# First expert tile's activation, gating and split moved from the start of the expert stage into the tail of the attention stage, with the scratch buffers placed over dead attention tensors

A Trainium2 kernel in raw Bass, reviewed for correctness before it was run.

## The reference

~~~python
import numpy as np
import jax
import jax.numpy as jnp
def _softmax(x, axis=-1):
    return jax.nn.softmax(x, axis=axis)
def _gelu(x):
    return jax.nn.gelu(x, approximate=True)
def _silu(x):
    return jax.nn.silu(x)
def _sigmoid(x):
    return jax.nn.sigmoid(x)
def _layernorm(x, axis=-1, eps=1e-05):
    m = jnp.mean(x, axis=axis, keepdims=True)
    v = jnp.var(x, axis=axis, keepdims=True)
    return (x - m) / jnp.sqrt(v + eps)
def _scatter_add(tgt, idx, src, axis=0):
    return tgt.at[idx].add(src)
def _segment_sum(src, seg, n):
    return jax.ops.segment_sum(src, seg, n)
kernel_name = 'mk_prb_d1_jaxref_r8_18aa20'
def setup_inputs(seed: int=0):
    np.random.seed(seed)
    _w = jnp.asarray
    def _L0_attn_setup():
        import jax, jax.numpy as jnp
        import numpy as np
        B, T, C = (4, 128, 256)
        H, DN, DR = (16, 128, 64)
        D = DN + DR
        Q_RANK, KV_RANK = (192, 64)
        ROPE_BASE = 10000.0
        def rope_cos_sin(seq_len, dim, dtype=jnp.float32):
            inv_freq = 1.0 / ROPE_BASE ** (jnp.arange(0, dim, 2, dtype=jnp.float32) / dim)
            t = jnp.arange(seq_len, dtype=jnp.float32)
            freqs = jnp.outer(t, inv_freq)
            return (jnp.cos(freqs).astype(dtype), jnp.sin(freqs).astype(dtype))
        def apply_rope(x, cos, sin):
            x1 = x[..., 0::2]
            x2 = x[..., 1::2]
            c = cos[None, :, None, :]
            s = sin[None, :, None, :]
            o1 = x1 * c - x2 * s
            o2 = x1 * s + x2 * c
            return jnp.stack([o1, o2], axis=-1).reshape(x.shape)
        key = jax.random.key(seed)
        ks = jax.random.split(key, 9)
        def g(k, shape, scale):
            return jax.random.normal(k, shape, dtype=jnp.float32) * scale
        return {'x': g(ks[0], (B, T, C), 1.0), 'wq_down': g(ks[1], (C, Q_RANK), C ** (-0.5)), 'wq_nope': g(ks[2], (Q_RANK, H * DN), Q_RANK ** (-0.5)), 'wq_rope': g(ks[3], (Q_RANK, H * DR), Q_RANK ** (-0.5)), 'wkv_down': g(ks[4], (C, KV_RANK), C ** (-0.5)), 'wv_up': g(ks[5], (KV_RANK, H * D), KV_RANK ** (-0.5)), 'wk_nope': g(ks[6], (KV_RANK, H * DN), KV_RANK ** (-0.5)), 'wk_rope': g(ks[7], (KV_RANK, H * DR), KV_RANK ** (-0.5)), 'wo': g(ks[8], (H * D, C), (H * D) ** (-0.5))}
    _L0_attn_in = _L0_attn_setup()
    def _L0_ffn_setup():
        import jax, jax.numpy as jnp
        import numpy as np
        TOP_K = 8
        def _masked_routing(router_logits):
            T, E = router_logits.shape
            sel_w, sel_e = jax.lax.top_k(router_logits, TOP_K)
            sel_w = jax.nn.softmax(sel_w.astype(jnp.float32), axis=1)
            rows = jnp.arange(T)[:, None]
            masked = jnp.zeros((T, E), dtype=jnp.float32).at[rows, sel_e].set(sel_w)
            count = jnp.zeros((E,), dtype=jnp.int32).at[sel_e.reshape(-1)].add(1)
            return (masked, count)
        key = jax.random.key(seed)
        k1, k2, k3, k4, k5 = jax.random.split(key, 5)
        B, S, H, E, I = (1, 256, 256, 32, 96)
        return {'hidden_states': jax.random.normal(k1, (B, S, H), dtype=jnp.float32), 'gate_w': jax.random.normal(k2, (E, H), dtype=jnp.float32) * H ** (-0.5), 'w_gate_proj': jax.random.normal(k3, (E, I, H), dtype=jnp.float32) * H ** (-0.5), 'w_up_proj': jax.random.normal(k4, (E, I, H), dtype=jnp.float32) * H ** (-0.5), 'w_down_proj': jax.random.normal(k5, (E, H, I), dtype=jnp.float32) * I ** (-0.5)}
    _L0_ffn_in = _L0_ffn_setup()
    _d = {'L0_attn_x': _L0_attn_in['x'], 'L0_attn_wq_down': _L0_attn_in['wq_down'], 'L0_attn_wq_nope': _L0_attn_in['wq_nope'], 'L0_attn_wq_rope': _L0_attn_in['wq_rope'], 'L0_attn_wkv_down': _L0_attn_in['wkv_down'], 'L0_attn_wv_up': _L0_attn_in['wv_up'], 'L0_attn_wk_nope': _L0_attn_in['wk_nope'], 'L0_attn_wk_rope': _L0_attn_in['wk_rope'], 'L0_attn_wo': _L0_attn_in['wo'], 'L0_ffn_gate_w': _L0_ffn_in['gate_w'], 'L0_ffn_w_gate_proj': _L0_ffn_in['w_gate_proj'], 'L0_ffn_w_up_proj': _L0_ffn_in['w_up_proj'], 'L0_ffn_w_down_proj': _L0_ffn_in['w_down_proj']}
    _x0 = _d['L0_attn_x']
    _d['L0_attn_x'] = jax.random.normal(jax.random.fold_in(jax.random.key(seed), 1), (2, 1024, 256), dtype=_x0.dtype)
    del _x0
    return _d
def reference(L0_attn_x, L0_attn_wq_down, L0_attn_wq_nope, L0_attn_wq_rope, L0_attn_wkv_down, L0_attn_wv_up, L0_attn_wk_nope, L0_attn_wk_rope, L0_attn_wo, L0_ffn_gate_w, L0_ffn_w_gate_proj, L0_ffn_w_up_proj, L0_ffn_w_down_proj):
    def _L0_attn_ref(x, wq_down, wq_nope, wq_rope, wkv_down, wv_up, wk_nope, wk_rope, wo):
        import jax, jax.numpy as jnp
        import numpy as np
        B, T, C = (4, 128, 256)
        H, DN, DR = (16, 128, 64)
        D = DN + DR
        Q_RANK, KV_RANK = (192, 64)
        ROPE_BASE = 10000.0
        def rope_cos_sin(seq_len, dim, dtype=jnp.float32):
            inv_freq = 1.0 / ROPE_BASE ** (jnp.arange(0, dim, 2, dtype=jnp.float32) / dim)
            t = jnp.arange(seq_len, dtype=jnp.float32)
            freqs = jnp.outer(t, inv_freq)
            return (jnp.cos(freqs).astype(dtype), jnp.sin(freqs).astype(dtype))
        def apply_rope(x, cos, sin):
            x1 = x[..., 0::2]
            x2 = x[..., 1::2]
            c = cos[None, :, None, :]
            s = sin[None, :, None, :]
            o1 = x1 * c - x2 * s
            o2 = x1 * s + x2 * c
            return jnp.stack([o1, o2], axis=-1).reshape(x.shape)
        b, t, c = x.shape
        q_latent = x @ wq_down
        kv_latent = x @ wkv_down
        q_c = (q_latent @ wq_nope).reshape(b, t, H, DN)
        q_r = (q_latent @ wq_rope).reshape(b, t, H, DR)
        v = (kv_latent @ wv_up).reshape(b, t, H, D)
        k_c = (kv_latent @ wk_nope).reshape(b, t, H, DN)
        k_r = (kv_latent @ wk_rope).reshape(b, t, H, DR)
        cos, sin = rope_cos_sin(t, DR, x.dtype)
        q_r = apply_rope(q_r, cos, sin)
        k_r = apply_rope(k_r, cos, sin)
        q = jnp.concatenate([q_c, q_r], axis=-1)
        k = jnp.concatenate([k_c, k_r], axis=-1)
        scale = 1.0 / D ** 0.5
        scores = jnp.einsum('bthd,bshd->bhts', q, k) * scale
        causal = jnp.tril(jnp.ones((t, t), dtype=bool))
        scores = jnp.where(causal[None, None], scores, jnp.finfo(scores.dtype).min)
        probs = jax.nn.softmax(scores, axis=-1)
        out = jnp.einsum('bhts,bshd->bthd', probs, v).reshape(b, t, H * D)
        return out @ wo
    def _L0_ffn_ref(hidden_states, gate_w, w_gate_proj, w_up_proj, w_down_proj):
        import jax, jax.numpy as jnp
        import numpy as np
        TOP_K = 8
        def _masked_routing(router_logits):
            T, E = router_logits.shape
            sel_w, sel_e = jax.lax.top_k(router_logits, TOP_K)
            sel_w = jax.nn.softmax(sel_w.astype(jnp.float32), axis=1)
            rows = jnp.arange(T)[:, None]
            masked = jnp.zeros((T, E), dtype=jnp.float32).at[rows, sel_e].set(sel_w)
            count = jnp.zeros((E,), dtype=jnp.int32).at[sel_e.reshape(-1)].add(1)
            return (masked, count)
        B, S, H = hidden_states.shape
        x = hidden_states.reshape(-1, H)
        router_logits = x @ gate_w.T
        masked_w, _count = _masked_routing(router_logits)
        g = jnp.einsum('th,eih->tei', x, w_gate_proj)
        u = jnp.einsum('th,eih->tei', x, w_up_proj)
        h = jax.nn.silu(g) * u
        h = h * masked_w[:, :, None]
        out = jnp.einsum('tei,ehi->th', h, w_down_proj)
        return out.reshape(B, S, H)
    x = L0_attn_x
    xn = _layernorm(x, axis=-1)
    x = x + _L0_attn_ref(xn, L0_attn_wq_down, L0_attn_wq_nope, L0_attn_wq_rope, L0_attn_wkv_down, L0_attn_wv_up, L0_attn_wk_nope, L0_attn_wk_rope, L0_attn_wo) + _L0_ffn_ref(xn, L0_ffn_gate_w, L0_ffn_w_gate_proj, L0_ffn_w_up_proj, L0_ffn_w_down_proj)
    return x
_drawn_inputs = setup_inputs
def setup_inputs(seed=0):
    import zlib
    import numpy as np
    out = dict(_drawn_inputs(seed))
    spreads = {}
    factors = {}
    for name, (base, spread) in spreads.items():
        noise = np.random.default_rng([zlib.crc32(name.encode()), seed]).standard_normal(out[name].shape)
        drawn = base * np.exp(spread * noise) if base else spread * noise
        out[name] = jnp.asarray(drawn.astype(out[name].dtype))
    for name, factor in factors.items():
        out[name] = (out[name] * factor).astype(out[name].dtype)
    return out
~~~

## The kernel before

This version passed the check below.

Parts that the change does not touch are left out, as marked.

~~~python
import numpy as np
import concourse.bass as bass
import concourse.mybir as mybir
from contextlib import ExitStack
F32 = mybir.dt.float32
F32R = mybir.dt.float32r
ALU = mybir.AluOpType
ACT = mybir.ActivationFunctionType
AXX, AXXY = mybir.AxisListType.X, mybir.AxisListType.XY
B, T, C = 2, 1024, 256
N = B * T
H, DN, DR = 16, 128, 64
D = DN + DR
QR, KVR = 192, 64
E, I, TOPK = 32, 96, 8
P = 128
NT = N // P
CH = 512
NCH = N // CH
TPC = CH // P
PAIRS = H // 2
SCALE = 1.0 / D ** 0.5
EPS = 1e-5
MASKED = -float(2 ** 120)
IT = E * I // P
PAIRSWAP = [x ^ 1 for x in range(32)]
# ... lines 27 to 29 left out
def tensors(nc, ctx, specs):
    return [ctx.enter_context(nc.sbuf_tensor(name, shape, dt)) for name, shape, dt in specs]
# ... lines 32 to 39 left out
def prepare(nc, d, keep):
    ctx = ExitStack()
    with ctx:
# ... lines 43 to 49 left out
        ps_t = [[ctx.enter_context(nc.psum_tensor(f"ps_t{h}{k}", [P, CH], F32)) for k in range(2)] for h in range(2)]
        ps_l = [ctx.enter_context(nc.psum_tensor(f"ps_l{k}", [P, CH], F32)) for k in range(3)]
        ps_n = ctx.enter_context(nc.psum_tensor("ps_n", [P, CH], F32))
        sem = lambda name: ctx.enter_context(nc.semaphore(name))
# ... lines 54 to 242 left out
        def _(pe):
            pe.wait_ge(ident_loaded, 16)
            def turn(g):
                ge(pe, xT_ready, 2 * (g - 1))
                for j in range(TPC):
                    t = g * TPC + j
                    pe.wait_ge(normed, t + 1)
                    for k in range(2):
                        nc.tensor.transpose(ps_t[g % 2][k][:, j * P:(j + 1) * P], xn[:, t, k * P:(k + 1) * P], ident[:, :]).then_inc(transposed, 1)
            def latents(g):
                s = slice(g * CH, (g + 1) * CH)
# ... lines 254 to 290 left out
            pe.wait_ge(a_first_loaded, 16)
            fold_nope(nc, keep["raw_a"], ps_t[0][0]).then_inc(folded, 1)
            latents(2)
            turn(3)
# ... lines 295 to 298 left out
ROUND = 1024
UNITS = ROUND // CH
SLOTS = 3
UP_AT, DOWN_AT, TW = C, 2 * C, 3 * C
TURN_EXPERTS = SLOTS * P // I
assert TURN_EXPERTS * I == SLOTS * P and IT % SLOTS == 0
def gate_or_up(nc, keep, out, q, tokens, w0):
    whi, wlo, xhi, xlo = keep["whi"][q], keep["wlo"][q], keep["xhi"], keep["xlo"]
    for k in range(2):
# ... lines 308 to 317 left out
ROUTED = 16 * 2
TILES = T // P
PROLOGUE = ["QR0", "KR0", "QL0", "QR1", "KR1", "QL1"]
STAGE = ["QR0", "Lp", "KR0", "QL0", "QR1", "KR1", "Yp0", "Yp1", "L0", "B", "QL1", "WA", "Y0", "Y1"]
TURNS = {"QR0": "W0", "KR0": "W1", "QL0": "W2", "QR1": "W3"}
SPARE = {"Lp": 0, "QR1": 0, "W3": 0, "KR0": 1, "KR1": 1, "W1": 1}
# ... lines 324 to 336 left out
FIRST, LATER, LAST = misc_order(first=True), misc_order(), misc_order(last=True)
AFTER_FIRST = len(PROLOGUE) + len(FIRST)
BEFORE_LAST = AFTER_FIRST + len(LATER) * (PAIRS - 2)
# ... lines 340 to 372 left out
TURNS_PER_S = turns_before(TILES)
U = 2 * TILES
# ... lines 375 to 378 left out
def attend(nc, d, keep):
    ctx = ExitStack()
    with ctx:
        khi, klo, kvn = keep["khi"], keep["klo"], keep["kvn"]
        qhi, qlo = ([keep[f"q{w}0"], [ctx.enter_context(nc.sbuf_tensor(f"q{w}1{e}", [P, T], F32R)) for e in range(2)]] for w in ("hi", "lo"))
# ... lines 384 to 394 left out
        prob = [[ctx.enter_context(nc.sbuf_tensor(f"prob{par}{e}", [P, (TILES - 1 + par) * P], F32)) for e in range(2)] for par in range(2)]
        pt = [ctx.enter_context(nc.sbuf_tensor(f"pt{par}", [P, 2, TILES - 1 + par, P], F32)) for par in range(2)]
        nm, lsum, linv = tensors(nc, ctx, [("nm", [P, 2], F32), ("lsum", [P, 2, TPC, 2], F32), ("linv", [P, 2, TPC, 2], F32)])
        yacc = keep["yacc"]
        bank = lambda name: ctx.enter_context(nc.psum_tensor(name, [P, CH], F32))
# ... lines 400 to 407 left out
        sem = lambda name: ctx.enter_context(nc.semaphore(name))
# ... lines 409 to 445 left out
        def _(sp):
# ... lines 447 to 453 left out
            sp.wait_ge(rope_sum, 4 * B * PAIRS)
            sp.dma_start(keep["xtf"][:, :, :], d["xT"][:, :, 0:ROUND]).then_inc(keep["xT_loaded"], 16)
            sp.wait_ge(a_split, 4 * PAIRS)
            sp.wait_ge(rope_in, 8 * B * PAIRS)
            for q in range(2):
                sp.dma_start(keep["raw"][q], d["e"][q]).then_inc(keep["w_loaded"][q], 16)
            sp.wait_ge(w_rows, NCH)
            for r in range(N // ROUND):
                sp.dma_start(d["wT"][r * E:(r + 1) * E, :], wst[:, r * ROUND:(r + 1) * ROUND]).then_inc(w_stored, 16)
            sp.dma_start(d["wT"][N // ROUND * E:, :], wst[0:TURN_EXPERTS, 0:ROUND]).then_inc(w_stored, 16)
            sp.wait_ge(w_stored, 16 * (N // ROUND + 1))
            load_routing(sp, d, keep["routing"][0], 0, 0, keep["routing_loaded"][0])
            sp.wait_ge(keep["xT_loaded"], 16)
            for q in range(2):
                sp.wait_ge(keep["w_loaded"][q], 16)
            sp.wait_ge(keep["routing_loaded"][0], ROUTED)
        @block.tensor
        def _(pe):
# ... lines 472 to 665 left out
            values(s, 1, t - 1)
            pe.wait_ge(keep["x_lo"], 2)
            pe.wait_ge(keep["expert_lo"], 1)
            pe.wait_ge(exp_done, s * U + 2 * t + 1)
            gate_or_up(nc, keep, ps_s[0][:, 0, :], 0, slice(0, CH), 0).then_inc(keep["gate_ready"], 1)
            for g in range(2):
                turn(s, t, 1, g)
            pe.wait_ge(widened, s * 2 + 2)
            pe.wait_ge(y_added, s * 4 + 2)
            spread(ps_x).then_inc(misc_ready, 1)
            gate_or_up(nc, keep, ps_s[0][:, 1, :], 0, slice(0, CH), UP_AT).then_inc(keep["up_ready"], 1)
            values(s, 1, t)
            gate_or_up(nc, keep, ps_s[1][:, 0, :], 0, slice(CH, 2 * CH), 0).then_inc(keep["gate_ready"], 1)
            gate_or_up(nc, keep, ps_s[1][:, 1, :], 0, slice(CH, 2 * CH), UP_AT).then_inc(keep["up_ready"], 1)
            pe.wait_ge(olo_done, 2 * s + 2)
            for m, out in enumerate((ps_x, ps_t[0])):
                out_products(out, m).then_inc(misc_ready, 1)
        @block.scalar
        def _(act):
# ... lines 685 to 698 left out
            def take_turned(s, t, e, g):
# ... lines 700 to 703 left out
                nc.scalar.activation(pt[t % 2][:, e, blocks[0]:blocks[-1] + 1, :].rearrange("p j q -> p (j q)"),
                                     ps_t[0][:, 0:len(blocks) * P], ACT.Copy).then_inc(copied[0], 1)
            def widen(s, c):
                act.wait_ge(linv_done, s * 2 + c + 1)
                ge(act, on_done, s * 2 + c)
                nc.scalar.activation(rec[:, :].rearrange("p (n o) -> p n o", o=64),
                                     linv[:, c, :, :].rearrange("p t (e o) -> p (t e) o", o=1).broadcast_to([P, 2 * TPC, 64]),
                                     ACT.Copy).then_inc(widened, 1)
            def take_reciprocals(n, ps):
                act.wait_ge(misc_ready, n + 1)
                nc.scalar.activation(rec[:, :], ps[:, :], ACT.Copy).then_inc(rec_copied, 1)
            def latent_hi(i, b, c, to_b):
                act.wait_ge(misc_ready, misc(i, b, f"QL{c}") + 1)
                ps = bank_of(b, f"QL{c}")
                cs = slice(c * CH, (c + 1) * CH)
                nc.scalar.activation(qhi[to_b][1][0:64, cs], ps[0:64, :], ACT.Copy).then_inc(hi_done, 1)
                nc.scalar.activation(qhi[to_b][0][64:P, cs], ps[64:P, :], ACT.Copy).then_inc(hi_done, 1)
            def rope_hi(s, c, to_b, which=(0, 1)):
                cs = slice(c * CH, (c + 1) * CH)
                for k in which:
                    g, to = 2 * c + k, khi if k else qhi
                    act.wait_ge(rope_sum, s * 4 + g + 1)
                    nc.scalar.activation(to[to_b][0][0:64, cs], t1[0:64, g, :], ACT.Copy).then_inc(hi_done, 1)
                    nc.scalar.activation(to[to_b][1][64:P, cs], t1[64:P, g, :], ACT.Copy).then_inc(hi_done, 1)
            def out_hi(s, c, last_y):
                act.wait_ge(on_done, s * 2 + c + 1)
                if last_y is not None:
                    act.wait_ge(misc_ready, last_y + 1)
                nc.scalar.activation(ohi[:, :], on[:, :], ACT.Copy).then_inc(ohi_done, 1)
            def store_turned(i, b, g):
                act.wait_ge(misc_ready, misc(i, b, f"W{g}") + 1)
                act.wait_ge(rope_lo, 8 * B * PAIRS)
                nc.scalar.activation(wst[:, g * CH:(g + 1) * CH], bank_of(b, f"W{g}")[0:E, :], ACT.Copy).then_inc(w_rows, 1)
            def body(i):
                for b in range(B):
# ... lines 739 to 741 left out
                    for t in range(TILES):
# ... lines 743 to 781 left out
                        if not more and t in (4, 5):
                            act.wait_ge(keep["xT_loaded"], 16)
                            nc.scalar.activation(keep["xhi"][t - 4][:, 0:ROUND], keep["xtf"][:, t - 4, :], ACT.Copy).then_inc(keep["x_hi"], 1)
                        if not more and t == TPC + 2:
                            act.wait_ge(keep["w_loaded"][0], 16)
                            nc.scalar.activation(keep["whi"][0], keep["raw"][0], ACT.Copy).then_inc(keep["expert_hi"], 1)
                        if t == TILES - 1 and is_first(i) and b == 0:
                            act.wait_ge(route_step, NT + 1)
                            nc.scalar.activation(shifted[:, :, :], shifted[:, :, :], ACT.Exp).then_inc(route_exp, 1)
            latent_hi(0, None, 1, 0)
            pairs_loop(act, body)
            s, t = 2 * PAIRS - 1, TILES - 1
            take_turned(s, t, 0, 0)
            widen(s, 1)
            take_turned(s, t, 1, 0)
            take_reciprocals(BEFORE_LAST + len(LAST), ps_x)
            out_hi(s, 1, BEFORE_LAST + len(LAST) - 1)
        @block.vector
        def _(dve):
            def rope_products(i, b, name, s):
                c = int(name[2])
                g = 2 * c + (name[0] == "K")
                ps = bank_of(b, name)
                ge(dve, rope_lo, (s - 1) * 8 + 2 * g + 2)
                dve.wait_ge(misc_ready, misc(i, b, name) + 1)
                nc.vector.tensor_tensor(t1[:, g, :], ps[:, :], cosv[:, c * CH:(c + 1) * CH], ALU.mult).then_inc(rope_in, 1)
                nc.vector.stream_shuffle(sh[:, g, :], ps[:, :], PAIRSWAP).then_inc(rope_in, 1)
            def latent_low(i, b, c, s, to_b):
                ps = bank_of(b, f"QL{c}")
                cs = slice(c * CH, (c + 1) * CH)
                dve.wait_ge(hi_done, s * 12 + 6 * c + 2)
                nc.vector.tensor_tensor(qlo[to_b][1][0:64, cs], ps[0:64, :], qhi[to_b][1][0:64, cs].bitcast(F32),
                                        ALU.subtract).then_inc(latent_lo, 1)
                nc.vector.tensor_tensor(qlo[to_b][0][64:P, cs], ps[64:P, :], qhi[to_b][0][64:P, cs].bitcast(F32),
                                        ALU.subtract).then_inc(latent_lo, 1)
            def split_a(i, b, p):
                dve.wait_ge(misc_ready, misc(i, b, "WA") + 1)
                nc.vector.tensor_copy(lhi[:, :], ps_x[:, 0:256]).then_inc(a_split, 1)
                dve.wait_ge(a_split, p * 4 + 1)
                nc.vector.tensor_tensor(llo[:, :], ps_x[:, 0:256], lhi[:, :].bitcast(F32), ALU.subtract).then_inc(a_split, 1)
                ge(dve, a_loaded, p * 16)
                nc.vector.tensor_copy(rhi[:, :], raw_a[:, 640:1024]).then_inc(a_split, 1)
                dve.wait_ge(a_split, p * 4 + 3)
                nc.vector.tensor_tensor(rlo[:, :], raw_a[:, 640:1024], rhi[:, :].bitcast(F32), ALU.subtract).then_inc(a_split, 1)
            def split_b(i, b):
                dve.wait_ge(misc_ready, misc(i, b, "B") + 1)
                nc.vector.tensor_copy(bhi[:, :], ps_x[:, 0:256]).then_inc(b_split, 1)
                dve.wait_ge(b_split, i * 2 + 1)
                nc.vector.tensor_tensor(blo[:, :], ps_x[:, 0:256], bhi[:, :].bitcast(F32), ALU.subtract).then_inc(b_split, 1)
            def maximum(s, t, e):
                halves = halves_of(t)
# ... lines 833 to 837 left out
            def take_turned(s, t, e, g):
# ... lines 839 to 842 left out
                nc.vector.tensor_copy(pt[t % 2][:, e, blocks[0]:blocks[-1] + 1, :].rearrange("p j q -> p (j q)"),
                                      ps_t[1][:, 0:len(blocks) * P]).then_inc(copied[1], 1)
            def invert(s, c):
                dve.wait_ge(exp_done, s * U + (c + 1) * 2 * TPC)
                ge(dve, rec_copied, s * 2 + c - 1)
                nc.vector.reciprocal(linv[:, c, :, :], lsum[:, c, :, :]).then_inc(linv_done, 1)
            def normalise(s, c):
                dve.wait_ge(rec_copied, s * 2 + c + 1)
                dve.wait_ge(pv_done, 2 * (s * TILES + (c + 1) * TPC))
                ge(dve, olo_done, s * 2 + c)
                nc.vector.tensor_tensor(on[:, :], ps_o[:, :], rec[:, :], ALU.mult).then_inc(on_done, 1)
            def add_out(n, ps, s, b, c, m):
                dve.wait_ge(misc_ready, n + 1)
                ge(dve, y_added, s * 4 + 2 * c + m - 4)
                first = (b * T + c * CH) // P + 2 * m
                held = yacc[:, first:first + 2, :].rearrange("p t c -> p (t c)")
                nc.vector.tensor_tensor(held, held, ps[:, :], ALU.add).then_inc(y_added, 1)
            def first_keys_low():
                for e, rows in ((0, slice(0, 64)), (1, slice(64, P))):
                    dve.wait_ge(hi_done, 6)
                    nc.vector.tensor_tensor(klo[0][e][rows, 0:CH], t1[rows, 1, :], khi[0][e][rows, 0:CH].bitcast(F32),
                                            ALU.subtract).then_inc(rope_lo, 1)
            def body(i):
                for b in range(B):
# ... lines 867 to 869 left out
                    for t in range(TILES):
# ... lines 871 to 918 left out
                        if not more and t == TILES - 1:
                            dve.wait_ge(keep["expert_hi"], 1)
                            nc.vector.tensor_tensor(keep["wlo"][0], keep["raw"][0], keep["whi"][0].bitcast(F32), ALU.subtract).then_inc(keep["expert_lo"], 1)
                        if is_first(i) and b == 0 and t in (5, 6, 7):
                            route_choice(t - 5)
                        if is_first(i) and b == 1 and t == 5:
                            route_weights()
            def route_choice(part):
# ... lines 927 to 929 left out
                elif part == 1:
                    dve.wait_ge(route_step, NT)
                    nc.vector.tensor_tensor(shifted[:, :, :], logits[:, :, :], top[:, :, 0:1].broadcast_to([P, NT, E]),
                                            ALU.subtract).then_inc(route_step, 1)
                else:
                    for t in range(NT):
                        nc.vector.match_replace(rest[:, t, :], top[:, t, :], logits[:, t, :], MASKED * 64).then_inc(route_step, 1)
            def route_weights():
# ... lines 938 to 940 left out
                dve.wait_ge(route_exp, 1)
                nc.vector.tensor_tensor(rest[:, :, :], rest[:, :, :], shifted[:, :, :], ALU.mult).then_inc(route_step, 1)
                dve.wait_ge(route_step, 2 * NT + 3)
                nc.vector.tensor_reduce(out=total[:, :], in_=rest[:, :, :], axis=AXX, op=ALU.add).then_inc(route_step, 1)
# ... lines 945 to 947 left out
                nc.vector.tensor_tensor(w2[:, :, :], rest[:, :, :], total[:, :].rearrange("p (n o) -> p n o", o=1).broadcast_to([P, NT, E]),
                                        ALU.mult).then_inc(route_step, 1)
            first_keys_low()
            rope_products(0, None, "QR1", 0)
            rope_products(0, None, "KR1", 0)
            for i in range(PAIRS):
                body(i)
            s, t = 2 * PAIRS - 1, TILES - 1
            n = BEFORE_LAST + len(LAST)
            invert(s, 1)
            take_turned(s, t, 0, 1)
            take_turned(s, t, 1, 1)
            normalise(s, 1)
            dve.wait_ge(ohi_done, s * 2 + 2)
            nc.vector.tensor_tensor(olo[:, :], on[:, :], ohi[:, :].bitcast(F32), ALU.subtract).then_inc(olo_done, 1)
            for m, ps in enumerate((ps_x, ps_t[0])):
                add_out(n + 1 + m, ps, s, 1, 1, m)
        @block.gpsimd
        def _(pool):
            def rope_sum_of(s, g):
                c = g // 2
                pool.wait_ge(rope_in, s * 8 + 2 * g + 2)
                nc.gpsimd.tensor_tensor(sh[:, g, :], sh[:, g, :], sinv[:, c * CH:(c + 1) * CH], ALU.mult).then_inc(rope_sin, 1)
                pool.wait_ge(rope_sin, s * 4 + g + 1)
                nc.gpsimd.tensor_tensor(t1[:, g, :], t1[:, g, :], sh[:, g, :], ALU.add).then_inc(rope_sum, 1)
            def rope_low(s, g, to_b, before):
                c = g // 2
                cs = slice(c * CH, (c + 1) * CH)
                hi, lo = (khi, klo) if g % 2 else (qhi, qlo)
                pool.wait_ge(*before)
                if before[0] is not rope_sum:
                    pool.wait_ge(rope_sum, s * 4 + g + 1)
                pool.wait_ge(hi_done, s * 12 + 6 * c + 2 + 2 * (g % 2 + 1))
                for e, rows in ((0, slice(0, 64)), (1, slice(64, P))):
                    ge(pool, rope_lo, s * 8 + 2 * g + e)
                    nc.gpsimd.tensor_tensor(lo[to_b][e][rows, cs], t1[rows, g, :], hi[to_b][e][rows, cs].bitcast(F32),
                                            ALU.subtract).then_inc(rope_lo, 1)
                pool.wait_ge(rope_lo, s * 8 + 2 * g + 2)
            def out_low(s, c):
                pool.wait_ge(ohi_done, s * 2 + c + 1)
                nc.gpsimd.tensor_tensor(olo[:, :], on[:, :], ohi[:, :].bitcast(F32), ALU.subtract).then_inc(olo_done, 1)
            def body(i):
                for b in range(B):
# ... lines 991 to 1002 left out
                    else:
                        for k in range(2):
                            pool.wait_ge(keep["x_hi"], k + 1)
                            nc.gpsimd.tensor_tensor(keep["xlo"][k][:, 0:ROUND], keep["xtf"][:, k, :],
                                                    keep["xhi"][k][:, 0:ROUND].bitcast(F32), ALU.subtract).then_inc(keep["x_lo"], 1)
                    out_low(s, 0)
                    if more:
                        rope_low(s + 1, 1, 1 - b, (olo_done, s * 2 + 1))
                        rope_low(s + 1, 2, 1 - b, (olo_done, s * 2 + 1))
                        rope_low(s + 1, 3, 1 - b, (olo_done, s * 2 + 1))
            for g in (2, 3):
                rope_sum_of(0, g)
            for g in (2, 3):
                rope_low(0, g, 0, (rope_sum, 4))
            pairs_loop(pool, body)
def mix(nc, d, keep, out):
    ctx = ExitStack()
    with ctx:
        yacc, w2, ident = keep["yacc"], keep["w2"], keep["ident"]
        xtf, xhi, xlo = (keep[name] for name in ("xtf", "xhi", "xlo"))
        raw, whi, wlo, routing = (keep[name] for name in ("raw", "whi", "wlo", "routing"))
        for held, name, width, dt in ((raw, "raw", TW, F32), (whi, "whi", TW, F32R), (wlo, "wlo", TW, F32R),
                                      (routing, "routing", ROUND, F32)):
            for q in range(len(held), SLOTS):
                held.append(ctx.enter_context(nc.sbuf_tensor(f"{name}{q}", [P, width], dt))[:, :])
        gs, hf, hh, hl = tensors(nc, ctx, [
            ("gs", [P, 2, CH], F32), ("hf", [P, 2, CH], F32), ("hh", [P, 2, CH], F32R), ("hl", [P, 2, CH], F32R)])
        bank = lambda name: ctx.enter_context(nc.psum_tensor(name, [P, CH], F32))
        ps_g, ps_u = ([keep["ps_s"][c][:, k, :] for c in range(UNITS)] for k in range(2))
        ps_y = [[bank(f"ps_y{c}{k}") for k in range(2)] for c in range(UNITS)]
        sem = lambda name: ctx.enter_context(nc.semaphore(name))
        x_loaded, w_loaded = keep["xT_loaded"], keep["w_loaded"]
        routing_loaded = keep["routing_loaded"]
        x_hi, x_lo, expert_hi, expert_lo = (keep[n] for n in ("x_hi", "x_lo", "expert_hi", "expert_lo"))
        gate_ready, up_ready, silu_done, gated, h_done, h_hi, h_lo, down_done = (
            keep["gate_ready"], keep["up_ready"], sem("silu_done"), sem("gated"), sem("h_done"),
            sem("h_hi"), sem("h_lo"), sem("down_done"))
        y_summed, stored = sem("y_summed"), sem("stored")
        block = ctx.enter_context(nc.Block())
        UR = IT * UNITS
        ROUNDS = N // ROUND
        TR = ROUND // P
        ov = out.rearrange("(n p) c -> p n c", p=P)
        def tiles_loop(engine, body):
            body(0)
            with engine.Fori(1, IT // SLOTS) as i:
                body(i)
        @block.sync
        def _(sp):
            for q in range(2, SLOTS):
                sp.dma_start(raw[q], d["e"][q]).then_inc(w_loaded[q], 16)
            for q in range(1, SLOTS):
                load_routing(sp, d, routing[q], q, 0, routing_loaded[q])
            for r in range(ROUNDS):
                def body(i):
                    for q in range(SLOTS):
                        sp.wait_ge(expert_lo, i * SLOTS + (r * IT + q + 1))
                        sp.dma_start(raw[q], d["e"][i * SLOTS + (q + SLOTS)]).then_inc(w_loaded[q], 16)
                        if not isinstance(i, int) or r or q:
                            before = (q - 1) % SLOTS
                            sp.wait_ge(gated, i * (SLOTS * UNITS) + (r * UR + q * UNITS))
                            load_routing(sp, d, routing[before], before, i + (r * (IT // SLOTS) + (q > 0)), routing_loaded[before])
                    if isinstance(i, int) and r + 1 < ROUNDS:
                        sp.wait_ge(x_lo, 2 * (r + 1))
                        sp.dma_start(xtf[:, :, :], d["xT"][:, :, (r + 1) * ROUND:(r + 2) * ROUND]).then_inc(x_loaded, 16)
                    if isinstance(i, int) and r:
                        sp.wait_ge(y_summed, r * 4)
# ... lines 1070 to 1076 left out
            for q in range(SLOTS):
                sp.wait_ge(w_loaded[q], 16 * (1 + ROUNDS * (IT // SLOTS)))
                sp.wait_ge(routing_loaded[q], ROUTED * ((q < SLOTS - 1) + ROUNDS * (IT // SLOTS)))
        @block.tensor
        def _(pe):
            def down(r, i, q, c, first):
                pe.wait_ge(h_lo, i * (SLOTS * UNITS) + (r * UR + q * UNITS + c + 1))
                if first:
                    ge(pe, y_summed, (r - 1) * 4 + 2 * c + 2 if r else 0)
                wide = slice(DOWN_AT, DOWN_AT + C)
                for t in range(TPC):
                    tokens, to = slice(t * P, (t + 1) * P), ps_y[c][t // 2][:, (t % 2) * C:(t % 2 + 1) * C]
                    nc.tensor.matmul(to, hh[:, c, tokens], whi[q][:, wide], start=first and t % 2 == 0, stop=False, skip_group_check=True)
                    nc.tensor.matmul(to, hh[:, c, tokens], wlo[q][:, wide], start=False, stop=False, skip_group_check=True)
                    mm = nc.tensor.matmul(to, hl[:, c, tokens], whi[q][:, wide], start=False, stop=True, skip_group_check=True)
                mm.then_inc(down_done, 1)
            for r in range(ROUNDS):
                pe.wait_ge(x_lo, 2 * r + 2)
                def body(i):
                    for q in range(SLOTS):
                        for c in range(UNITS):
                            n = i * (SLOTS * UNITS) + (r * UR + q * UNITS + c)
                            tokens = slice((r * UNITS + c) * CH, (r * UNITS + c + 1) * CH)
                            if c == 0:
                                pe.wait_ge(expert_lo, i * SLOTS + (r * IT + q + 1))
                            if not (isinstance(i, int) and r == 0 and q == 0):
                                ge(pe, silu_done, n - 1)
                                gate_or_up(nc, keep, ps_g[c], q, tokens, 0).then_inc(gate_ready, 1)
                                ge(pe, h_done, n - 1)
                                gate_or_up(nc, keep, ps_u[c], q, tokens, UP_AT).then_inc(up_ready, 1)
                            if c:
                                down(r, i, q, c - 1, isinstance(i, int) and q == 0)
                            elif q:
                                down(r, i, q - 1, UNITS - 1, isinstance(i, int) and q == 1)
                            elif not isinstance(i, int):
                                down(r, i - 1, SLOTS - 1, UNITS - 1, False)
                            elif r:
                                down(r - 1, IT // SLOTS - 1, SLOTS - 1, UNITS - 1, False)
                tiles_loop(pe, body)
            down(ROUNDS - 1, IT // SLOTS - 1, SLOTS - 1, UNITS - 1, False)
        @block.scalar
        def _(act):
            def split_x(r):
                act.wait_ge(x_loaded, 16 * (r + 1))
                for k in range(2):
                    nc.scalar.activation(xhi[k][:, r * ROUND:(r + 1) * ROUND], xtf[:, k, :], ACT.Copy).then_inc(x_hi, 1)
            def split_weights(turn, q, n):
                act.wait_ge(w_loaded[q], turn * 16 + 16)
                ge(act, down_done, n * UNITS - UNITS * (SLOTS - 1))
                nc.scalar.activation(whi[q], raw[q], ACT.Copy).then_inc(expert_hi, 1)
            for r in range(ROUNDS):
                def body(i):
                    for q in range(SLOTS):
                        for c in range(UNITS):
                            n = i * (SLOTS * UNITS) + (r * UR + q * UNITS + c)
                            act.wait_ge(gate_ready, n + 1)
                            ge(act, h_done, n - 1)
                            nc.scalar.activation(gs[:, c, :], ps_g[c][:, :], ACT.Silu).then_inc(silu_done, 1)
                            if c == 0:
                                split_weights(i + (r * (IT // SLOTS) + (q == SLOTS - 1)), (q + 1) % SLOTS, i * SLOTS + (r * IT + q + 1))
                            act.wait_ge(h_done, n + 1)
                            nc.scalar.activation(hh[:, c, :], hf[:, c, :], ACT.Copy).then_inc(h_hi, 1)
                    if isinstance(i, int) and r + 1 < ROUNDS:
                        split_x(r + 1)
                tiles_loop(act, body)
        @block.vector
        def _(dve):
            def split_x(r):
                for k in range(2):
                    dve.wait_ge(x_hi, 2 * r + k + 1)
                    at = slice(r * ROUND, (r + 1) * ROUND)
                    nc.vector.tensor_tensor(xlo[k][:, at], xtf[:, k, :], xhi[k][:, at].bitcast(F32), ALU.subtract).then_inc(x_lo, 1)
            def split_weights(q, n):
                dve.wait_ge(expert_hi, n + 1)
                nc.vector.tensor_tensor(wlo[q], raw[q], whi[q].bitcast(F32), ALU.subtract).then_inc(expert_lo, 1)
            def take_sums(r, c):
                dve.wait_ge(down_done, (r + 1) * UR - (UNITS - 1 - c))
                for k in range(2):
                    at = r * TR + c * TPC + 2 * k
                    held = yacc[:, at:at + 2, :].rearrange("p t c -> p (t c)")
                    nc.vector.tensor_tensor(held, held, ps_y[c][k][:, :], ALU.add).then_inc(y_summed, 1)
            for r in range(ROUNDS):
                def body(i):
                    for q in range(SLOTS):
                        for c in range(UNITS):
                            n = i * (SLOTS * UNITS) + (r * UR + q * UNITS + c)
                            dve.wait_ge(silu_done, n + 1)
                            dve.wait_ge(routing_loaded[q], i * ROUTED + (r * (IT // SLOTS) + 1) * ROUTED)
                            nc.vector.tensor_tensor(gs[:, c, :], gs[:, c, :], routing[q][:, c * CH:(c + 1) * CH], ALU.mult).then_inc(gated, 1)
                            dve.wait_ge(gated, n + 1)
                            dve.wait_ge(up_ready, n + 1)
                            ge(dve, h_lo, n - 1)
                            nc.vector.tensor_tensor(hf[:, c, :], gs[:, c, :], ps_u[c][:, :], ALU.mult).then_inc(h_done, 1)
                            if c == 0:
                                split_weights((q + 1) % SLOTS, i * SLOTS + (r * IT + q + 1))
                            if isinstance(i, int) and r and q == 0 and c == 0:
                                take_sums(r - 1, UNITS - 1)
                    if isinstance(i, int) and r + 1 < ROUNDS:
                        split_x(r + 1)
                tiles_loop(dve, body)
                take_sums(r, 0)
                if r == ROUNDS - 1:
                    take_sums(r, UNITS - 1)
        @block.gpsimd
        def _(pool):
            for r in range(ROUNDS):
                def body(i):
                    for q in range(SLOTS):
                        for c in range(UNITS):
                            n = i * (SLOTS * UNITS) + (r * UR + q * UNITS + c)
                            pool.wait_ge(h_hi, n + 1)
                            ge(pool, down_done, n - 1)
                            nc.gpsimd.tensor_tensor(hl[:, c, :], hf[:, c, :], hh[:, c, :].bitcast(F32), ALU.subtract).then_inc(h_lo, 1)
                tiles_loop(pool, body)
def build(nc, d, out):
    ctx = ExitStack()
    with ctx:
        keep = {}
        for name, shape, dt in (("ident", [P, P], F32), ("w2", [P, NT, E], F32), ("yacc", [P, NT, C], F32),
                                ("q1hi", [P, N], F32R), ("q1lo", [P, N], F32R), ("q2", [P, N], F32R), ("kv", [P, N], F32R),
                                ("keys0", [P, 4, T], F32R), ("t1", [P, 4, CH], F32), ("xtf", [P, 2, ROUND], F32),
                                ("cosv", [P, T], F32), ("sinv", [P, T], F32), ("raw_a", [P, 1024], F32)):
            keep[name] = ctx.enter_context(nc.sbuf_tensor(name, shape, dt))
        keep["xhi"], keep["xlo"] = (keep["q1hi"], keep["q1lo"]), (keep["q2"], keep["kv"])
        keep["routing"] = [keep["sinv"][:, 0:ROUND]]
        keep["raw"] = [keep[name][:, 0:TW] for name in ("raw_a", "cosv")]
        keep["whi"], keep["wlo"] = [keep["keys0"][:, 2, 0:TW]], [keep["keys0"][:, 3, 0:TW]]
        assert T >= TW and T >= ROUND
        for name in ("xT_loaded", "x_hi", "x_lo", "expert_hi", "expert_lo", "gate_ready", "up_ready"):
            keep[name] = ctx.enter_context(nc.semaphore(name))
        keep["routing_loaded"] = [ctx.enter_context(nc.semaphore(f"routing_loaded{q}")) for q in range(SLOTS)]
        keep["w_loaded"] = [ctx.enter_context(nc.semaphore(f"w_loaded{q}")) for q in range(SLOTS)]
        with ExitStack() as inner:
            for name, shape, dt in (("kvn", [P, NT, KVR], F32), ("logits", [P, NT, E], F32),
                                    ("causal", [P, T], F32), ("raw_b", [96, 1280], F32),
                                    ("rhi", [P, 384], F32R), ("rlo", [P, 384], F32R), ("lhi", [P, 256], F32R), ("llo", [P, 256], F32R)):
                keep[name] = inner.enter_context(nc.sbuf_tensor(name, shape, dt))
            for w in ("khi", "klo"):
                keep[w] = [[keep["keys0"][:, 2 * (w == "klo") + e, :] for e in range(2)]]
                keep[w] += [[inner.enter_context(nc.sbuf_tensor(f"{w}{b}{e}", [P, T], F32R)) for e in range(2)] for b in range(1, B)]
            keep["a_split"] = inner.enter_context(nc.semaphore("a_split"))
            keep["causal_loaded"] = inner.enter_context(nc.semaphore("causal_loaded"))
            for w in ("qhi", "qlo"):
                keep[w + "0"] = [inner.enter_context(nc.sbuf_tensor(f"{w}0{e}", [P, T], F32R)) for e in range(2)]
            for name in ("misc_ready", "rope_in", "rope_sin", "rope_sum", "hi_done", "latent_lo", "rope_lo"):
                keep[name] = inner.enter_context(nc.semaphore(name))
            prepare(nc, d, keep)
            keep["ps_s"] = [ctx.enter_context(nc.psum_tensor(f"ps_s{e}", [P, 2, CH], F32)) for e in range(2)]
            attend(nc, d, keep)
        mix(nc, d, keep, out)
def laid_out(inputs):
    g = {k: np.asarray(v) for k, v in inputs.items()}
    wqd, wkvd = g["L0_attn_wq_down"], g["L0_attn_wkv_down"]
    wl = np.concatenate([wqd, wqd[:, P:], wkvd, wkvd], axis=1)
    wkg = np.concatenate([wkvd, g["L0_ffn_gate_w"].T], axis=1)
    rows = lambda w: np.ascontiguousarray(w.reshape(2, P, -1).transpose(1, 0, 2))
# ... lines 1233 to 1259 left out
    pair_rows = np.tile(np.repeat(np.arange(DR // 2), 2), 2)
# ... lines 1261 to 1269 left out
def kernel(**inputs):
# ... lines 1271 to 1274 left out
    d = {k[3:]: nc.dram_tensor(k, v.shape, mybir.dt.from_np(v.dtype), kind="ExternalInput").ap() for k, v in arrays.items()}
    d["xT"] = nc.dram_tensor("xT_scratch", [P, 2, N], F32, kind="Internal").ap()
    d["wT"] = nc.dram_tensor("wT_scratch", [N // ROUND * E + TURN_EXPERTS, ROUND], F32, kind="Internal").ap()
    out = nc.dram_tensor("out_0", [N, C], F32, kind="ExternalOutput").ap()
# ... lines 1279 to 1282 left out
~~~

## The change

The tail of `attend` already computes the gate and up products of the first expert tile, but their consumers waited until `mix` began. This version runs both Silus, the first unit's routing multiply, up multiply and hi/lo split, and the split of the second tile's weights in that tail, between the last output products. To do so, `gs` and `hf` become views of `t1`, `hh` and `hl` views of the batch-0 query tiles, and `whi[1]`/`wlo[1]` views of the batch-0 keys. The semaphores involved move to `build`. `mix` skips the finished units, and the tensor engine's first down products are reordered to follow the next tile's gate or up products.

~~~diff
--- before.py
+++ after.py
@@ -794,9 +794,19 @@
             take_turned(s, t, 0, 0)
             widen(s, 1)
             take_turned(s, t, 1, 0)
             take_reciprocals(BEFORE_LAST + len(LAST), ps_x)
+            def silu(c):
+                act.wait_ge(keep["gate_ready"], c + 1)
+                act.wait_ge(w_stored, 16 * (N // ROUND + 1))
+                nc.scalar.activation(keep["gs"][:, c, :], ps_s[c][:, 0, :], ACT.Silu).then_inc(keep["silu_done"], 1)
+            silu(0)
             out_hi(s, 1, BEFORE_LAST + len(LAST) - 1)
+            act.wait_ge(keep["w_loaded"][1], 16)
+            nc.scalar.activation(keep["whi"][1], keep["raw"][1], ACT.Copy).then_inc(keep["expert_hi"], 1)
+            silu(1)
+            act.wait_ge(keep["h_done"], 1)
+            nc.scalar.activation(keep["hh"][:, 0, :], keep["hf"][:, 0, :], ACT.Copy).then_inc(keep["h_hi"], 1)
         @block.vector
         def _(dve):
             def rope_products(i, b, name, s):
                 c = int(name[2])
@@ -957,12 +967,21 @@
             invert(s, 1)
             take_turned(s, t, 0, 1)
             take_turned(s, t, 1, 1)
             normalise(s, 1)
+            gs, hf = keep["gs"], keep["hf"]
+            dve.wait_ge(keep["silu_done"], 1)
+            dve.wait_ge(keep["routing_loaded"][0], ROUTED)
+            nc.vector.tensor_tensor(gs[:, 0, :], gs[:, 0, :], keep["routing"][0][:, 0:CH], ALU.mult).then_inc(keep["gated"], 1)
             dve.wait_ge(ohi_done, s * 2 + 2)
             nc.vector.tensor_tensor(olo[:, :], on[:, :], ohi[:, :].bitcast(F32), ALU.subtract).then_inc(olo_done, 1)
-            for m, ps in enumerate((ps_x, ps_t[0])):
-                add_out(n + 1 + m, ps, s, 1, 1, m)
+            dve.wait_ge(keep["gated"], 1)
+            dve.wait_ge(keep["up_ready"], 1)
+            nc.vector.tensor_tensor(hf[:, 0, :], gs[:, 0, :], ps_s[0][:, 1, :], ALU.mult).then_inc(keep["h_done"], 1)
+            add_out(n + 1, ps_x, s, 1, 1, 0)
+            dve.wait_ge(keep["expert_hi"], 2)
+            nc.vector.tensor_tensor(keep["wlo"][1], keep["raw"][1], keep["whi"][1].bitcast(F32), ALU.subtract).then_inc(keep["expert_lo"], 1)
+            add_out(n + 2, ps_t[0], s, 1, 1, 1)
         @block.gpsimd
         def _(pool):
             def rope_sum_of(s, g):
                 c = g // 2
@@ -1014,8 +1033,10 @@
                 rope_sum_of(0, g)
             for g in (2, 3):
                 rope_low(0, g, 0, (rope_sum, 4))
             pairs_loop(pool, body)
+            pool.wait_ge(keep["h_hi"], 1)
+            nc.gpsimd.tensor_tensor(keep["hl"][:, 0, :], keep["hf"][:, 0, :], keep["hh"][:, 0, :].bitcast(F32), ALU.subtract).then_inc(keep["h_lo"], 1)
 def mix(nc, d, keep, out):
     ctx = ExitStack()
     with ctx:
         yacc, w2, ident = keep["yacc"], keep["w2"], keep["ident"]
@@ -1024,20 +1045,19 @@
         for held, name, width, dt in ((raw, "raw", TW, F32), (whi, "whi", TW, F32R), (wlo, "wlo", TW, F32R),
                                       (routing, "routing", ROUND, F32)):
             for q in range(len(held), SLOTS):
                 held.append(ctx.enter_context(nc.sbuf_tensor(f"{name}{q}", [P, width], dt))[:, :])
-        gs, hf, hh, hl = tensors(nc, ctx, [
-            ("gs", [P, 2, CH], F32), ("hf", [P, 2, CH], F32), ("hh", [P, 2, CH], F32R), ("hl", [P, 2, CH], F32R)])
+        gs, hf, hh, hl = (keep[name] for name in ("gs", "hf", "hh", "hl"))
         bank = lambda name: ctx.enter_context(nc.psum_tensor(name, [P, CH], F32))
         ps_g, ps_u = ([keep["ps_s"][c][:, k, :] for c in range(UNITS)] for k in range(2))
         ps_y = [[bank(f"ps_y{c}{k}") for k in range(2)] for c in range(UNITS)]
         sem = lambda name: ctx.enter_context(nc.semaphore(name))
         x_loaded, w_loaded = keep["xT_loaded"], keep["w_loaded"]
         routing_loaded = keep["routing_loaded"]
         x_hi, x_lo, expert_hi, expert_lo = (keep[n] for n in ("x_hi", "x_lo", "expert_hi", "expert_lo"))
         gate_ready, up_ready, silu_done, gated, h_done, h_hi, h_lo, down_done = (
-            keep["gate_ready"], keep["up_ready"], sem("silu_done"), sem("gated"), sem("h_done"),
-            sem("h_hi"), sem("h_lo"), sem("down_done"))
+            keep["gate_ready"], keep["up_ready"], keep["silu_done"], keep["gated"], keep["h_done"],
+            keep["h_hi"], keep["h_lo"], sem("down_done"))
         y_summed, stored = sem("y_summed"), sem("stored")
         block = ctx.enter_context(nc.Block())
         UR = IT * UNITS
         ROUNDS = N // ROUND
@@ -1098,14 +1118,20 @@
                             n = i * (SLOTS * UNITS) + (r * UR + q * UNITS + c)
                             tokens = slice((r * UNITS + c) * CH, (r * UNITS + c + 1) * CH)
                             if c == 0:
                                 pe.wait_ge(expert_lo, i * SLOTS + (r * IT + q + 1))
-                            if not (isinstance(i, int) and r == 0 and q == 0):
-                                ge(pe, silu_done, n - 1)
-                                gate_or_up(nc, keep, ps_g[c], q, tokens, 0).then_inc(gate_ready, 1)
-                                ge(pe, h_done, n - 1)
-                                gate_or_up(nc, keep, ps_u[c], q, tokens, UP_AT).then_inc(up_ready, 1)
-                            if c:
+                            opening = isinstance(i, int) and r == 0
+                            if opening and q == 0:
+                                continue
+                            ge(pe, silu_done, n - 1)
+                            gate_or_up(nc, keep, ps_g[c], q, tokens, 0).then_inc(gate_ready, 1)
+                            if opening and q == 1 and c:
+                                down(r, i, 0, 1, True)
+                            ge(pe, h_done, n - 1)
+                            gate_or_up(nc, keep, ps_u[c], q, tokens, UP_AT).then_inc(up_ready, 1)
+                            if opening and q == 1 and c == 0:
+                                down(r, i, 0, 0, True)
+                            elif c:
                                 down(r, i, q, c - 1, isinstance(i, int) and q == 0)
                             elif q:
                                 down(r, i, q - 1, UNITS - 1, isinstance(i, int) and q == 1)
                             elif not isinstance(i, int):
@@ -1128,14 +1154,20 @@
                 def body(i):
                     for q in range(SLOTS):
                         for c in range(UNITS):
                             n = i * (SLOTS * UNITS) + (r * UR + q * UNITS + c)
-                            act.wait_ge(gate_ready, n + 1)
-                            ge(act, h_done, n - 1)
-                            nc.scalar.activation(gs[:, c, :], ps_g[c][:, :], ACT.Silu).then_inc(silu_done, 1)
+                            opening = isinstance(i, int) and r == 0 and q == 0
+                            if opening and c == 0:
+                                continue
+                            if not opening:
+                                act.wait_ge(gate_ready, n + 1)
+                                ge(act, h_done, n - 1)
+                                nc.scalar.activation(gs[:, c, :], ps_g[c][:, :], ACT.Silu).then_inc(silu_done, 1)
                             if c == 0:
                                 split_weights(i + (r * (IT // SLOTS) + (q == SLOTS - 1)), (q + 1) % SLOTS, i * SLOTS + (r * IT + q + 1))
                             act.wait_ge(h_done, n + 1)
+                            if isinstance(i, int) and r == 0 and q == 1:
+                                act.wait_ge(down_done, c + 1)
                             nc.scalar.activation(hh[:, c, :], hf[:, c, :], ACT.Copy).then_inc(h_hi, 1)
                     if isinstance(i, int) and r + 1 < ROUNDS:
                         split_x(r + 1)
                 tiles_loop(act, body)
@@ -1159,8 +1191,10 @@
                 def body(i):
                     for q in range(SLOTS):
                         for c in range(UNITS):
                             n = i * (SLOTS * UNITS) + (r * UR + q * UNITS + c)
+                            if isinstance(i, int) and r == 0 and n == 0:
+                                continue
                             dve.wait_ge(silu_done, n + 1)
                             dve.wait_ge(routing_loaded[q], i * ROUTED + (r * (IT // SLOTS) + 1) * ROUTED)
                             nc.vector.tensor_tensor(gs[:, c, :], gs[:, c, :], routing[q][:, c * CH:(c + 1) * CH], ALU.mult).then_inc(gated, 1)
                             dve.wait_ge(gated, n + 1)
@@ -1183,8 +1217,10 @@
                 def body(i):
                     for q in range(SLOTS):
                         for c in range(UNITS):
                             n = i * (SLOTS * UNITS) + (r * UR + q * UNITS + c)
+                            if isinstance(i, int) and n == 0:
+                                continue
                             pool.wait_ge(h_hi, n + 1)
                             ge(pool, down_done, n - 1)
                             nc.gpsimd.tensor_tensor(hl[:, c, :], hf[:, c, :], hh[:, c, :].bitcast(F32), ALU.subtract).then_inc(h_lo, 1)
                 tiles_loop(pool, body)
@@ -1199,11 +1235,15 @@
             keep[name] = ctx.enter_context(nc.sbuf_tensor(name, shape, dt))
         keep["xhi"], keep["xlo"] = (keep["q1hi"], keep["q1lo"]), (keep["q2"], keep["kv"])
         keep["routing"] = [keep["sinv"][:, 0:ROUND]]
         keep["raw"] = [keep[name][:, 0:TW] for name in ("raw_a", "cosv")]
-        keep["whi"], keep["wlo"] = [keep["keys0"][:, 2, 0:TW]], [keep["keys0"][:, 3, 0:TW]]
+        keep["whi"] = [keep["keys0"][:, 2, 0:TW], keep["keys0"][:, 0, 0:TW]]
+        keep["wlo"] = [keep["keys0"][:, 3, 0:TW], keep["keys0"][:, 1, 0:TW]]
+        keep["gs"], keep["hf"] = keep["t1"][:, 0:2, :], keep["t1"][:, 2:4, :]
+        keep["qhi0"] = [ctx.enter_context(nc.sbuf_tensor(f"qhi0{e}", [P, T], F32R)) for e in range(2)]
+        keep["hh"], keep["hl"] = (keep["qhi0"][e][:, :].rearrange("p (c n) -> p c n", c=2) for e in range(2))
         assert T >= TW and T >= ROUND
-        for name in ("xT_loaded", "x_hi", "x_lo", "expert_hi", "expert_lo", "gate_ready", "up_ready"):
+        for name in ("xT_loaded", "x_hi", "x_lo", "expert_hi", "expert_lo", "gate_ready", "up_ready", "silu_done", "gated", "h_done", "h_hi", "h_lo"):
             keep[name] = ctx.enter_context(nc.semaphore(name))
         keep["routing_loaded"] = [ctx.enter_context(nc.semaphore(f"routing_loaded{q}")) for q in range(SLOTS)]
         keep["w_loaded"] = [ctx.enter_context(nc.semaphore(f"w_loaded{q}")) for q in range(SLOTS)]
         with ExitStack() as inner:
@@ -1215,10 +1255,9 @@
                 keep[w] = [[keep["keys0"][:, 2 * (w == "klo") + e, :] for e in range(2)]]
                 keep[w] += [[inner.enter_context(nc.sbuf_tensor(f"{w}{b}{e}", [P, T], F32R)) for e in range(2)] for b in range(1, B)]
             keep["a_split"] = inner.enter_context(nc.semaphore("a_split"))
             keep["causal_loaded"] = inner.enter_context(nc.semaphore("causal_loaded"))
-            for w in ("qhi", "qlo"):
-                keep[w + "0"] = [inner.enter_context(nc.sbuf_tensor(f"{w}0{e}", [P, T], F32R)) for e in range(2)]
+            keep["qlo0"] = [inner.enter_context(nc.sbuf_tensor(f"qlo0{e}", [P, T], F32R)) for e in range(2)]
             for name in ("misc_ready", "rope_in", "rope_sin", "rope_sum", "hi_done", "latent_lo", "rope_lo"):
                 keep[name] = inner.enter_context(nc.semaphore(name))
             prepare(nc, d, keep)
             keep["ps_s"] = [ctx.enter_context(nc.psum_tensor(f"ps_s{e}", [P, 2, CH], F32)) for e in range(2)]
~~~

## The check

The check is the build for the chip, then a run in the instruction-level simulator with its race detector on. The run must end, and the outputs must be finite and agree with the reference within bounds. The ways it can end:

A. it passes
B. a data race: two accesses to the same memory (SBUF, PSUM or DRAM) that nothing orders, a PSUM bank conflict among them
C. a semaphore race: a wait that different increments can meet, or an increment or clear that is not ordered with a wait and can change what the wait sees
D. deadlock or hang: instructions wait on each other for ever, whether the build finds the cycle, the simulator stops, or the run times out
E. NaN or inf turns up in an output or on the way
F. wrong values: finite, but they differ from the reference by more than the check allows
G. a read of memory that was never written or still holds another tile's data, or an access out of bounds
H. the build refuses the kernel: no space, an operand or instruction that the hardware rules do not allow, or a check of the builder such as low-precision accumulation
I. the chip stops the program with an error

## The review, before the run

The riskiest part is the new aliasing, because much of `attend` is not shown.

**`t1` as `gs`/`hf`.**
- Its rope users are DVE, Pool and ACT. `store_turned` makes ACT wait `rope_lo >= 8 * B * PAIRS` before it writes `wst`, so all rope readers are done.
- That wait suggests `wst` is itself a view of `t1`; both hold 2048 columns. `silu` waits `w_stored >= 16 * (N // ROUND + 1)` = 48, which is the full total of the three DMAs reading `wst`.
- DVE writes `hf[:, 0]` only after `silu_done` and so inherits that order.

**`keys0[:, 0:2]` as `whi[1]`/`wlo[1]`, `qhi0` as `hh`/`hl`.**
- The tail works on batch 1, so the last PE reads of batch-0 queries and keys are one stage earlier in PE order.
- ACT writes `whi[1]` after `misc_ready` waits on later PE work. `hh` follows `h_done`, which follows `up_ready`. Pool's `hl` follows `h_hi`.
- Pool's reads of `khi`/`qhi` in `rope_low` are covered by the same `rope_lo` wait.
- `raw[1]` is waited with `w_loaded[1] >= 16`. DVE's `wlo[1]` waits `expert_hi >= 2`.

**PSUM.** Each `ps_s[c][:, k, :]` is 512 fp32, one bank by the Trainium skill's PSUM page. ACT reads `[:, 0]` while PE fills `[:, 1]`, a different bank. DVE reads `ps_s[0][:, 1]` after `up_ready >= 1`, while PE works on `ps_x`, `ps_o`, `ps_s[1]` or `ps_t[0]`.

**Deadlock in the tail.**
- Beyond the ACT work ahead of it, `silu(0)` needs only the early gate product and the `w_stored` total.
- DVE's gating needs `silu_done` and `routing_loaded[0]`, neither of which waits for DVE's tail from the gating on.
- `out_hi` needs `on_done`, issued before DVE waits on `silu_done`.
- `expert_hi` 2 follows `out_hi`. `h_hi` needs `h_done` 1, which needs `up_ready` 1. No cycle appears.

**Counts entering `mix`.** `gate_ready`, `up_ready`, `silu_done`, `expert_hi` and `expert_lo` are 2. `gated`, `h_done`, `h_hi` and `h_lo` are 1.
- ACT skips n=0 including its `split_weights`, and skips only the Silu at n=1.
- DVE and Pool skip n=0 only. DVE n=1 waits `silu_done >= 2` and `up_ready >= 2`, both met.
- Each of these semaphores is incremented by one engine.
- SP reloads `routing[0]` only at `gated >= 2`, after unit 1 has used it.

**Reordered downs, the place deserving least trust.** In round 0 the PE order is now gate2, up2, down0, gate3, down1, up3, down2, then (tile 2) gate4, up4, down3.
- Every down occurs once. `first` is true for (0,0) and (0,1), and false for (1,0) and (1,1). The two units accumulate in separate banks.
- Formerly `up_ready` n+1 implied down n-2. For n=2 this no longer holds, since down0 follows up2. The added `act.wait_ge(down_done, c + 1)` restores it before `hh[:, 0]` is rewritten.
- Pool's `ge(pool, down_done, n - 1)` already protects `hl`. From n=4, down2 precedes gate4 again, so the old argument resumes.
- down1 before up3 waits `h_lo >= 2`. That needs unit 1 on DVE, ACT and Pool, none of which depends on up3.
- The weight slot for tile 3 waits `down_done >= 2`, reached at down1.

**Loops.** With a register `i`, and in round 1, every new condition is false and the old code path remains.

**Shapes, dtypes, space.** The views are `[P, 2, 512]`. `qhi0` and `keys0` are F32R, `t1` is F32, matching the former tensors. `qhi0` moves to the outer scope, so the `attend` peak is unchanged and `mix` allocates less. Five more semaphores stay live earlier. `mix` extends `whi`/`wlo` from length 2, allocating only slot 2.

**Numerics.** The formulas and routing columns `0:CH` are the same, and per-bank accumulation order is unchanged.

Residual risk lies in unseen aliases in the omitted `attend` lines.

A 88%, B 4%, C 1%, D 2%, E 0.5%, F 2%, G 1%, H 1%, I 0.5%

Forecast: A

## The result

The version passed the check. It also gave the right result on a Trainium2 chip.

## An earlier try

An earlier version of this change failed with a data race:

~~~text
RaceCondition: Single-core race (core 0)
WRITE(qhi00) without proper synchronization with prior op READ(qhi00) which is PE instruction #4558, but this WRITE is only synchronized with PE instructions through #4556.
Prior Instruction I-6790 :  PE Matmult out=[dt.float32@ps_y00_set:[[512, 128], [1, 256]]] in=[dt.float32r@keys0_set+3584:[[4096, 128], [1, 256]], dt.float32r@qhi00_set:[[1024, 128], [1, 128]]] start_tensor_calc=False stop_tensor_calc=False tile_size=(128, 128) tile_position=(0, 0) 
Current Instruction I-7489 : ACT Activation wait:S[h_done]>=3 out=[dt.float32r@qhi00_set:[[1024, 128], [1, 512]]] in=[dt.float32@t1_set+1024:[[2048, 128], [1, 512]], 0, 1, 0] func=ActivationFunctionType.Copy  update:S[h_hi]++1
~~~

From that version to this one:

~~~diff
--- before.py
+++ after.py
@@ -1159,18 +1159,20 @@
                             if opening and c == 0:
                                 continue
                             if not opening:
                                 act.wait_ge(gate_ready, n + 1)
                                 ge(act, h_done, n - 1)
                                 nc.scalar.activation(gs[:, c, :], ps_g[c][:, :], ACT.Silu).then_inc(silu_done, 1)
                             if c == 0:
                                 split_weights(i + (r * (IT // SLOTS) + (q == SLOTS - 1)), (q + 1) % SLOTS, i * SLOTS + (r * IT + q + 1))
                             act.wait_ge(h_done, n + 1)
+                            if isinstance(i, int) and r == 0 and q == 1:
+                                act.wait_ge(down_done, c + 1)
                             nc.scalar.activation(hh[:, c, :], hf[:, c, :], ACT.Copy).then_inc(h_hi, 1)
                     if isinstance(i, int) and r + 1 < ROUNDS:
                         split_x(r + 1)
                 tiles_loop(act, body)
         @block.vector
         def _(dve):
             def split_x(r):
                 for k in range(2):
                     dve.wait_ge(x_hi, 2 * r + k + 1)
~~~

## Which parts matter

Each of these was run through the same check:

- the change without its part at lines 798 to 964 (from `out_hi(s, 1, BEFORE_LAST + len(LAST) - 1)`) of the kernel before: deadlocked ("DeadlockException: Deadlock detected! / simulate(): machine quiescent with 6 timeline(s) still parked — deadlock: /   core 0 I-6502: parked on SemWait { wait: SyncWait { sync_type: semaphore, id: 110, ant_name: Some("h_hi"), wait_mode: sem_ge_imm, wait_value: Some(1), wait_reg: None }, receive_overhead_ns: 35 }")
- the change without its part at lines 1038 to 1107 (from `keep["gate_ready"], keep["up_ready"], sem("silu_done"), sem("gated"), `) of the kernel before: was refused by the build ("AssertionError: semaphore name "silu_done" already allocated /   line 1312, in kernel: build(nc, d, out) /   line 1259, in build: mix(nc, d, keep, out)")
- the change without its part at lines 1132 to 1138 (from `act.wait_ge(gate_ready, n + 1)`) of the kernel before: failed with a data race ("PsumBankConflict: PSUM bank conflict (core 0): Activation READ(ps_s0) and the earlier PE WRITE(ps_s0) both use PSUM bank 0, partitions 0-31, and nothing orders them: the earlier instruction is PE instruction #4546 and engine Activation is only synchronized with PE instructions through #4544. Two engines may not access one 2048-byte PSUM bank within the same 32-partition quadrant at the same time, reads included and whether or not their bytes overlap (here partitions 0-127 on PE and 0-127 on Activation): the bank is one single-ported RAM per partition and")

## Why

**Reuse of `hh`, decided by the earlier try.** In the kernel before, the tensor engine's opening order was down0, gate2, up2, down1. The wait `h_done >= 3` therefore implied `up_ready >= 3`, and so a finished down0. The new order is gate2, up2, down0, gate3, down1, up3, down2. `up_ready` 3 now comes before down0.

The race report shows exactly this. Its write waits `h_done>=3`, which is unit n=2, and reads `t1` at 1024, which is `hf[:, 0]`. Its prior read takes `keys0` at 3584 = 3·1024 + 512, which is `wlo[0]` at `DOWN_AT`. It also takes columns 0 to 127 of `qhi00` and writes `ps_y00`. That is the second matmul of down0's first token block. ACT was ordered only through #4556, which fits the end of up2.

`act.wait_ge(down_done, c + 1)` closes the hole: for c=0 it waits for down0. For c=1 it adds nothing by counting, because down1 precedes up3 and `h_done` 4 needs `up_ready` 4. From n=4 on, down2 again precedes gate4. A wait kept only for c=0 is not run.

`hl` needed no new line. Pool's `ge(pool, down_done, n - 1)` already asks for 1 at n=2.

**Skipping the units already done.** The tail issues both Silus and raises `silu_done` to 2. The tensor engine's `ge(pe, silu_done, n - 1)` at n=2 needs only 1, so gate2 may overwrite `ps_g[0]` at once. With ACT's skips in `mix` removed, and with them the `down_done` wait that lies in the same part, ACT repeats the Silu of finished units behind a `gate_ready` value that is already met. That run ended in a PSUM bank conflict between an ACT read and a PE write of `ps_s0`. With the skips, gate2 and gate3 overwrite only what the tail's Silus have read.

**The handover of the first unit.** In code order, Pool's `pool.wait_ge(keep["h_hi"], 1)` stands at the end of `attend`. The increment it needs is ACT's copy into `hh[:, 0]`, at the end of ACT's tail in the same function. With the tail part removed, that copy is gone. The next `h_hi` increment in code order is ACT's n=1 copy in `mix`, which waits `h_done >= 2`. DVE's n=1 waits `silu_done >= 2`, which nothing then supplies. Pool so waits for an increment that nobody issues in `attend`; where the other parked timelines stood is not shown. The run deadlocked on an `h_hi` wait of value 1, and Pool's is the only such wait left.

**Semaphores.** `mix` must take the five semaphores from `keep`. With its old `sem("silu_done")` restored, the build refused the duplicate name.

**Weights of the second tile.** ACT waits `w_loaded[1]` 16 before writing `whi[1]`. DVE waits `expert_hi` 2 before writing `wlo[1]`, and PE waits `expert_lo` 2 before gate2. The views lie over batch-0 keys, whose last use by PE should precede the last batch-1 stage; the lines with PE's score products are left out.

**Not settled.** `silu` waits `w_stored` for 16·3 = 48 before it writes into `t1`. That fits `wst` being a view of `t1`, but the line that would say so is left out. No run removed this wait alone, so whether it is needed is not run. The gain in speed is not shown. The safety of the key and query views rests on the clean race detector, together with code that is only partly printed.

## On a chip

A simulator pass checks the orderings under its own model; on the chip two engines that access one PSUM bank and quadrant at the same time can raise an error status and get wrong data, as the Trainium skill's PSUM page measures. The result above states that this version gave the right result on a Trainium2 chip; how many runs that covers, and what time it took, nothing shown says.

## The review in hindsight

The forecast was right. The step that decided it is the review's rebuilt tensor-engine order, "gate2, up2, down0, gate3, down1, up3, down2", followed by "Formerly `up_ready` n+1 implied down n-2. For n=2 this no longer holds, since down0 follows up2."

That passage and the sentence after it name the race that the earlier try reports, with the right unit and the right buffer. The review also pointed to the line that closes it, `act.wait_ge(down_done, c + 1)`, and checked that down1, now before up3, does not depend on up3. It also named this as the place that deserves the least trust.

The counts entering `mix` were right too. The review said that ACT skips n=0 and only the Silu at n=1. The run without those skips failed, which shows that the point mattered.

One small omission: the review speaks of the added wait for `hh[:, 0]` alone and leaves the c=1 half unmentioned. Its own order shows that this half is already implied, because down1 precedes up3.

Its argument for `t1` rests on "That wait suggests `wst` is itself a view of `t1`", an inference that it worded as one and that no run tests.

## What to carry to other kernels

When matmuls are reordered on one engine, list which semaphore values used to imply that an earlier read had finished, and check each buffer rewrite against the new order. Here moving down0 after up2 left `h_done` true too early, and a direct wait on `down_done` restored the order. When work moves from a loop into code before it, check engine by engine that exactly the work already issued is skipped. Waits whose counts are already met can otherwise let repeated work run against the next writes.
